# A change to a kernel

A Trainium2 kernel in raw Bass. Each change is traced through the code before it is run; then its result is given, and at the end why.

## The inputs

The reference program's inputs, by name, type and shape:

~~~text
x: float32 [32, 128, 2048]
cond_128: float32 [32, 128]
fside_S_0: float32 [128]
L0_cond_weight: float32 [128, 32, 9]
L0_cond_c_weight: float32 [128, 128]
L1_cond_W0: float32 [128, 128]
L1_cond_b0: float32 [128]
L1_cond_W1: float32 [128, 128]
L1_cond_b1: float32 [128]
L1_cond_W2: float32 [128, 8]
L1_cond_b2: float32 [8]
L1_cond_weight: float32 [8, 128, 128, 1]
L1_cond_bias_k: float32 [8, 128]
L2_cond_W0: float32 [128, 128]
L2_cond_b0: float32 [128]
L2_cond_W1: float32 [128, 128]
L2_cond_b1: float32 [128]
L2_cond_W2: float32 [128, 8]
L2_cond_b2: float32 [8]
L2_cond_weight: float32 [8, 128, 128, 1]
L2_cond_bias_k: float32 [8, 128]
L3_cond_weight: float32 [128, 32, 9]
L3_cond_c_weight: float32 [128, 128]
~~~

## The kernel

This version passes the check below. Parts that the changes do not touch are left out, as marked.

~~~python
from contextlib import ExitStack
import concourse.bass as bass
from concourse import mybir
F32 = mybir.dt.float32
F32R = mybir.dt.float32r
ALU = mybir.AluOpType
ACT = mybir.ActivationFunctionType
AX = mybir.AxisListType
N, C, L = 32, 128, 2048
G = 4
GC = C // G
TAPS, PAD = 9, 4
PH = C // GC
S = L // PH
JB = 3
SLOTS = PH * JB + PH - 1
FIRST = PH - 1
K = 8
# ... lines 19 to 25 stand in the diff
        def sb(name, shape, dt=F32):
            return ctx.enter_context(nc.sbuf_tensor(name, shape, dt))
        def sem(name):
            return ctx.enter_context(nc.semaphore(name))
        x_in = [sb(f"x_in{i}", [C, L]) for i in range(2)]
        x_phase = sb("x_phase", [C, PH, S])
        x_tap = sb("x_tap", [C, G, S])
        x_hi = [sb(f"x_hi{i}", [C, G, S + 2], F32R) for i in range(2)]
        x_lo = [sb(f"x_lo{i}", [C, G, S + 2], F32R) for i in range(2)]
        y_tap = sb("y_tap", [C, G, S])
        y_phase = sb("y_phase", [C, PH, S])
        y_hi = sb("y_hi", [C, PH, S], F32R)
        y_lo = sb("y_lo", [C, PH, S], F32R)
        z_phase = sb("z_phase", [C, PH, S])
        z_tap = sb("z_tap", [C, G, S])
        z_hi = [sb(f"z_hi{i}", [C, G, S + 2], F32R) for i in range(2)]
        z_lo = [sb(f"z_lo{i}", [C, G, S + 2], F32R) for i in range(2)]
        out_sb = [sb(f"out_sb{i}", [C, L]) for i in range(2)]
        taps0_hi = sb("taps0_hi", [C, JB, G, C], F32R)
        taps0_lo = sb("taps0_lo", [C, JB, G, C], F32R)
        taps3_hi = sb("taps3_hi", [C, JB, G, C], F32R)
        taps3_lo = sb("taps3_lo", [C, JB, G, C], F32R)
        mix1_w = sb("mix1_w", [C, K, C])
        mix2_wT = sb("mix2_wT", [C, K, C])
        mat1 = sb("mat1", [C, C])
        mat2T = sb("mat2T", [C, C])
        acc1 = sb("acc1", [C, C])
# ... lines 53 to 93 stand in the diff
        ps = ctx.enter_context(nc.psum_tensor("ps", [C, 8, 512], F32))
        conv_w_in = [sem(f"conv_w_in{l}") for l in range(2)]
# ... lines 96 to 101 stand in the diff
        ident_step = sem("ident_step")
        padded_step = [sem(f"padded_step{l}") for l in range(2)]
        windows_cut = [sem(f"windows_cut{l}") for l in range(2)]
        windows_done = [sem(f"windows_done{l}") for l in range(2)]
        taps_hi_done = [sem(f"taps_hi_done{l}") for l in range(2)]
        taps_lo_done = [sem(f"taps_lo_done{l}") for l in range(2)]
        condT_psum = sem("condT_psum")
        condT_done = sem("condT_done")
# ... lines 110 to 116 stand in the diff
        max_done = sem("max_done")
        exp_done = sem("exp_done")
        att_step = sem("att_step")
# ... lines 120 to 128 stand in the diff
        x_loaded = [sem(f"x_loaded{i}") for i in range(2)]
        x_phased = sem("x_phased")
        x_relaid = sem("x_relaid")
        x_split = sem("x_split")
        conv0_done = sem("conv0_done")
        y_evac = sem("y_evac")
        y_relaid = sem("y_relaid")
        y_split = sem("y_split")
        mats_step = sem("mats_step")
        cur_done = sem("cur_done")
        prod_done = sem("prod_done")
        prod_split = sem("prod_split")
        mix_done = sem("mix_done")
        z_evac = sem("z_evac")
        z_relaid = sem("z_relaid")
        z_split = sem("z_split")
        conv3_done = sem("conv3_done")
        bias_done = sem("bias_done")
        out_evac = sem("out_evac")
        out_stored = [sem(f"out_stored{i}") for i in range(2)]
        block = ctx.enter_context(nc.Block())
        def wait(eng, s, value):
            if not isinstance(value, int) or value > 0:
                eng.wait_ge(s, value)
        class Step:
            def __init__(self, half, parity):
# ... lines 155 to 165 stand in the diff
            with eng.Fori(LOOP[0], LOOP[1]) as half:
                one(Step(half, 0))
                one(Step(half, 1))
# ... lines 169 to 186 stand in the diff
                    sp.dma_start(x_tap[:, g, :], x_phase[GC * g:GC * g + GC, :, :]).then_inc(x_relaid, DMA)
            def relay_y(t):
                read, written = count(2 * t.i), [count(G * t.i + g + 1) for g in range(G)]
                wait(sp, y_split, read)
                for g in range(G):
                    wait(sp, y_evac, written[g])
                    sp.dma_start(y_phase[GC * g:GC * g + GC, :, :], y_tap[:, g, :]).then_inc(y_relaid, DMA)
            def relay_z(t):
                written, read = count(2 * t.i), count(2 * (t.i - 1))
                wait(sp, z_evac, written)
                wait(sp, z_split, read)
# ... lines 198 to 232 stand in the diff
            pool.wait_ge(ident_step, 1)
            pool.affine_select(out=ident[:, :], in_=ident[:, :], compare_op=ALU.not_equal, fill=1.0, base=0,
# ... lines 235 to 242 stand in the diff
            def phase_x(t, d):
                b = t.i + d
                act.wait_ge(x_loaded[t.par(d)], DMA * (t.pair(d) + 1))
                wait(act, x_relaid, RELAY * b)
                act.activation(x_phase[:, :, :], x_in[t.par(d)][:, :].rearrange("c (s p) -> c p s", p=PH),
# ... lines 248 to 275 stand in the diff
                wait(act, out_stored[t.par(0)], DMA * t.pair(-2))
                o = out_sb[t.par(0)][:, :].rearrange("c (s p) -> c p s", p=PH)
                for g in range(G):
                    act.wait_ge(conv3_done, G * b + g + 1)
                    for q in range(PH):
# ... lines 281 to 371 stand in the diff
                    for l, (w, mat, acc) in enumerate(((mix1_w, mat1, acc1), (mix2_wT, mat2T, acc2))):
                        src, dst = (acc, mat) if k % 2 else (mat, acc)
                        if k:
                            dve.wait_ge(mats_step, 2 * K * b + 2 * (k - 1) + l + 1)
                        dve.scalar_tensor_tensor(out=dst[:, :], in0=w[:, k, :], scalar=cur[:, K * l + k:K * l + k + 1],
# ... lines 377 to 437 stand in the diff
                    dve.tensor_copy(srep[:, :, q, :], side_in.rearrange("d (g o) -> d g o", g=G))\
# ... lines 439 to 464 stand in the diff
                dve.wait_ge(att_step, 2 * l + 1)
                dve.tensor_scalar(att[l], att_exp[l], att_inv[l], None, ALU.mult).then_inc(att_step, 1)
            dve.wait_ge(att_step, 4)
            dve.tensor_tensor(out=spread[:, :, :],
                              in0=soft[:, 16:32].rearrange("n (a k) -> n a k", a=1).to_broadcast([N, N, 2 * K]),
                              in1=ident[0:N, 0:N].rearrange("n (m a) -> n m a", a=1).to_broadcast([N, N, 2 * K]),
                              op=ALU.mult).then_inc(spread_done, 1)
# ... lines 472 to 490 stand in the diff
                n = 0
                for j in range(JB):
                    for w, a in ((w_hi, hi), (w_hi, lo), (w_lo, hi)):
                        last = pe.matmul(ps[:, bank, :], w[:, j, g, :], a[:, g, j:j + S], start=(n == 0),
                                         stop=(n == 3 * JB - 1))
                        n += 1
# ... lines 497 to 504 stand in the diff
                conv_tile(g, g, x_hi[t.par(0)], x_lo[t.par(0)], taps0_hi, taps0_lo, conv0_done)
# ... lines 506 to 512 stand in the diff
                        wait(pe, out_evac, G * PH * (b - 1))
                    if q == 2 and t.has(0):
                        pe.wait_ge(y_evac, G * t.i + 2)
                    for n, (w, a) in enumerate(((prod_hi, y_hi), (prod_hi, y_lo), (prod_lo, y_hi))):
# ... lines 517 to 532 stand in the diff
                        wait(pe, out_evac, G * PH * b)
                    if g == 2 and t.has(-1):
# ... lines 535 to 557 stand in the diff
                    o = ps[:, 7, 256 + 128 * l + N * g:256 + 128 * l + N * g + N]
                    pe.matmul(o, ctx_rep[l][:, 128 * g:128 * g + 128], condT, start=True, stop=False)
                    last = pe.matmul(o, side_rep[l][:, 128 * g:128 * g + 128], ones[0:1, 0:N], start=False, stop=True)
# ... lines 561 to 567 stand in the diff
                    at = 64 + 32 * (2 * m + l)
                    last = pe.matmul(ps[:, 6, at:at + 32], mlp_w[l][m], condT if m == 0 else hid[l][0],
                                     start=True, stop=True)
                last.then_inc(hidden_psum, 1)
            def logits():
                pe.wait_ge(hidden_done, 4)
                for l in range(2):
                    o = ps[0:N, 6, 192 + K * l:192 + K * l + K]
                    pe.matmul(o, hid[l][1], key_w[l], start=True, stop=False)
                    last = pe.matmul(o, ones[0:1, 0:N], key_b[l], start=False, stop=True)
                last.then_inc(logits_psum, 1)
            pe.wait_ge(ident_step, 3)
            pe.wait_ge(cond_arrived, DMA)
# ... lines 581 to 625 stand in the diff
        'L1_cond_bias_k', 'L2_cond_W0', 'L2_cond_b0', 'L2_cond_W1', 'L2_cond_b1', 'L2_cond_W2', 'L2_cond_b2',
        'L2_cond_weight', 'L2_cond_bias_k', 'L3_cond_weight', 'L3_cond_c_weight']
def kernel(**inputs):
    import numpy as _np
    import concourse.bacc as _bacc
    from concourse import mybir as _mybir
    from concourse.bass_utils import run_bass_kernel_spmd as _run
    nc = _bacc.Bacc("TRN2", target_bir_lowering=False, num_devices=1)
    arrays, a = {}, {}
    for name in _INS:
        v = _np.ascontiguousarray(inputs[name])
        if v.ndim == 4:
            v = v.reshape(v.shape[:3])
        arrays[f"in_{name}"] = v
        a[name] = nc.dram_tensor(f"in_{name}", v.shape, _mybir.dt.from_np(v.dtype), kind="ExternalInput").ap()
    out = nc.dram_tensor("out", (N, C, L), F32, kind="ExternalOutput").ap()
    mixes = [[a[f"L{l}_cond_{n}"] for n in ("W0", "b0", "W1", "b1", "W2", "b2", "weight", "bias_k")] for l in (1, 2)]
# ... lines 643 to 646 left out
~~~

## The check

Each version is built for the chip and then run in the instruction-level simulator with its race detector on. The run must end, and the outputs must be finite and agree with the reference within bounds. A version can fail by a data race, a semaphore race, a deadlock, NaN or inf, wrong values, a read of memory that it has not written, or a refusal by the build. The simulator fills memory that was never written with NaN and refuses most reads of bytes that still belong to an earlier tile.

## Change 1, to the kernel above

~~~diff
--- before.py
+++ after.py
@@ -19,7 +19,8 @@
 D = 128
 DMA = 16
 RELAY = G * DMA
-TAB = 2 * K + 2
+ATT = 2 * K
+BIAS = 2 * G + 1
 def conditioned_residual_kernel(nc, x, cond, side, conv0_w, ctx0_w, mix1, mix2, conv3_w, ctx3_w, out):
     ctx = ExitStack()
     with ctx:
@@ -53,41 +54,41 @@
         acc2 = sb("acc2", [C, C])
         prod_hi = sb("prod_hi", [C, C], F32R)
         prod_lo = sb("prod_lo", [C, C], F32R)
-        mix_tab = sb("mix_tab", [C, N, TAB])
-        mix_cur = [sb(f"mix_cur{i}", [C, TAB]) for i in range(2)]
-        mix_bias = [sb(f"mix_bias{i}", [C, 1]) for i in range(2)]
-        bias_tab = sb("bias_tab", [C, N + 2, 2 * G])
-        bias_cur = [sb(f"bias_cur{i}", [C, 2 * G]) for i in range(2)]
+        att_tab = sb("att_tab", [C, N, ATT])
+        att_cur = [sb(f"att_cur{i}", [C, ATT]) for i in range(2)]
+        agg = sb("agg", [C, 2, N])
+        bias_tab = sb("bias_tab", [C, N + 2, BIAS])
+        bias_cur = [sb(f"bias_cur{i}", [C, BIAS]) for i in range(2)]
         ident = sb("ident", [C, C])
         ones = sb("ones", [GC, C])
-        z0 = z_tap[:, :, :].rearrange("c g s -> c (g s)")
-        padded3 = z0[:, 0:GC * SLOTS].rearrange("o (c k) -> o c k", k=SLOTS)
-        conv3_in = z0[:, 512:512 + GC * TAPS].rearrange("o (c k) -> o c k", k=TAPS)
-        padded0 = z0[:, 1024:1024 + GC * SLOTS].rearrange("o (c k) -> o c k", k=SLOTS)
-        conv0_in = z0[:, 1536:1536 + GC * TAPS].rearrange("o (c k) -> o c k", k=TAPS)
-        windows = z_phase[:, :, :].rearrange("c p s -> c (p s)")[:, 0:JB * PH * C]\
-            .rearrange("o (j q m) -> o j q m", j=JB, q=PH)
-        o0 = out_sb[0]
-        ctx_in = [o0[:, 128 * l:128 * l + 128] for l in range(2)]
-        ctx_rep = [o0[:, 256 + 512 * l:256 + 512 * l + 512] for l in range(2)]
-        cond_in = o0[0:N, 1280:1408]
-        condT = o0[:, 1408:1440]
-        side_in = o0[0:1, 1440:1568]
-        o1 = out_sb[1]
-        side_rep = [o1[0:1, 512 * l:512 * l + 512] for l in range(2)]
+        o0, o1 = out_sb[0], out_sb[1]
+        padded0 = o0[:, 0:GC * SLOTS].rearrange("o (c k) -> o c k", k=SLOTS)
+        conv0_in = o0[:, 480:480 + GC * TAPS].rearrange("o (c k) -> o c k", k=TAPS)
+        padded3 = o0[:, 768:768 + GC * SLOTS].rearrange("o (c k) -> o c k", k=SLOTS)
+        conv3_in = o0[:, 1248:1248 + GC * TAPS].rearrange("o (c k) -> o c k", k=TAPS)
+        side_rep = [o0[0:1, 1536:2048], z_phase[0:1, 3, :]]
+        windows = [b[:, :, :].rearrange("c p s -> c (p s)")[:, 0:JB * PH * C]
+                   .rearrange("o (j q m) -> o j q m", j=JB, q=PH) for b in (z_phase, z_tap)]
+        z3 = z_tap[:, 3, :]
+        ctx_in = [z3[:, 128 * l:128 * l + 128] for l in range(2)]
+        condT = z3[:, 256:256 + N]
+        cond_in = z3[0:N, 288:416]
+        ctx_rep = [o1[:, 512 * l:512 * l + 512] for l in range(2)]
+        side_in = sb("side_in", [1, C])[:, :]
         mlp_w = [[o1[:, 1024 + 256 * l + 128 * m:1152 + 256 * l + 128 * m] for m in range(2)] for l in range(2)]
         mlp_b = [[o1[:, 1536 + 2 * l + m:1537 + 2 * l + m] for m in range(2)] for l in range(2)]
         key_w = [o1[:, 1544 + K * l:1544 + K * l + K] for l in range(2)]
         key_b = [o1[0:1, 1560 + K * l:1560 + K * l + K] for l in range(2)]
         bias_k = [o1[0:K, 1576 + 128 * l:1704 + 128 * l] for l in range(2)]
-        hid = [[o1[:, 1832 + 64 * l + 32 * m:1864 + 64 * l + 32 * m] for m in range(2)] for l in range(2)]
+        hid = [[o1[:, 1832 + 32 * (2 * l + m):1864 + 32 * (2 * l + m)] for m in range(2)] for l in range(2)]
+        mixed_terms = o0[:, 0:N * K].rearrange("c (n k) -> c n k", k=K)
+        mixed_sum = o0[:, 480:480 + N]
         soft = sb("soft", [N, 64])
         att_exp = [soft[:, K * l:K * l + K] for l in range(2)]
         att = [soft[:, 16 + K * l:16 + K * l + K] for l in range(2)]
         att_max = [soft[:, 32 + l:33 + l] for l in range(2)]
         att_sum = [soft[:, 34 + l:35 + l] for l in range(2)]
         att_inv = [soft[:, 36 + l:37 + l] for l in range(2)]
-        attT = [soft[0:K, 0:1]] * 2
         attT_sb = sb("attT_sb", [K, 2, N])
         spread = sb("spread", [N, N, 2 * K])
         mix2_in = y_phase[:, :, :].rearrange("c p s -> c (p s)")[:, 0:K * C].rearrange("o (k i) -> o k i", i=C)
@@ -96,6 +97,7 @@
         ctx_w_in = [sem(f"ctx_w_in{l}") for l in range(2)]
         cond_arrived = sem("cond_arrived")
         side_arrived = sem("side_arrived")
+        mlp_w_arrived = sem("mlp_w_arrived")
         mlp_arrived = sem("mlp_arrived")
         mix1_arrived = sem("mix1_arrived")
         mix2_arrived = sem("mix2_arrived")
@@ -110,7 +112,7 @@
         ctxT_psum = [sem(f"ctxT_psum{l}") for l in range(2)]
         ctx_rep_done = [sem(f"ctx_rep_done{l}") for l in range(2)]
         bias_psum = [sem(f"bias_psum{l}") for l in range(2)]
-        bias_tab_done = [sem(f"bias_tab_done{l}") for l in range(2)]
+        bias_tab_done = sem("bias_tab_done")
         hidden_psum = sem("hidden_psum")
         hidden_done = sem("hidden_done")
         logits_psum = sem("logits_psum")
@@ -120,9 +122,12 @@
         spread_done = sem("spread_done")
         attT_psum = sem("attT_psum")
         attT_done = sem("attT_done")
-        tab_psum = sem("tab_psum")
+        att_tab_psum = sem("att_tab_psum")
+        att_tab_done = sem("att_tab_done")
         agg_psum = sem("agg_psum")
-        mix_tab_done = sem("mix_tab_done")
+        agg_done = sem("agg_done")
+        mixed_psum = sem("mixed_psum")
+        mixed_step = sem("mixed_step")
         mix2T_psum = sem("mix2T_psum")
         mix2T_done = sem("mix2T_done")
         halo_done = sem("halo_done")
@@ -155,11 +160,13 @@
                 self.half, self.parity, self.i = half, parity, 2 * half + parity
             def has(self, d):
                 return not isinstance(self.half, int) or 0 <= self.i + d < N
+            def at(self, i):
+                return isinstance(self.half, int) and self.i == i
             def par(self, d):
                 return (self.parity + d) % 2
             def pair(self, d):
                 return self.half + (self.parity + d) // 2
-        LOOP = (2, (N - 2) // 2)
+        LOOP = (2, (N - 4) // 2)
         def steps(eng, one):
             for i in range(2 * LOOP[0]):
                 one(Step(i // 2, i % 2) if i else first)
@@ -169,18 +176,22 @@
             for i in range(2 * LOOP[1], N + 2):
                 one(Step(i // 2, i % 2))
         first = Step(0, 0)
+        def window_bank(l, j):
+            return (j, (4, 5, 7)[j])[l]
+        def x_splits(b):
+            return 2 * (b + G)
         @block.sync
         def _(sp):
             def count(value):
-                return value if isinstance(value, int) else sp.snap(value)
+                return value if isinstance(value, int) else sp.snap(sp.to_reg(value))
             def load_x(t, d):
-                b = count(t.i + d)
-                read = count(t.i + d - 1)
+                b, read = count(t.i + d), count(t.i + d - 1)
                 src = x[b]
                 wait(sp, x_phased, read)
                 sp.dma_start(x_in[t.par(d)][:, :], src).then_inc(x_loaded[t.par(d)], DMA)
             def relay_x(t, d):
-                written, read = count(t.i + d + 1), count(2 * (t.i + d))
+                b = t.i + d
+                written, read = count(b + 1), 0 if t is first and d == 0 else count(x_splits(b - 1))
                 wait(sp, x_split, read)
                 wait(sp, x_phased, written)
                 for g in range(G):
@@ -198,35 +209,54 @@
                 for g in range(G):
                     sp.dma_start(z_tap[:, g, :], z_phase[GC * g:GC * g + GC, :, :]).then_inc(z_relaid, DMA)
             def store(t):
-                b = count(t.i - 2)
-                written = count(G * PH * (t.i - 1))
+                b, written = count(t.i - 3), count(G * PH * (t.i - 2))
                 dst = out[b]
                 wait(sp, out_evac, written)
-                sp.dma_start(dst, out_sb[t.par(0)][:, :]).then_inc(out_stored[t.par(0)], DMA)
+                sp.dma_start(dst, out_sb[t.par(-3)][:, :]).then_inc(out_stored[t.par(-3)], DMA)
             def one(t):
-                if t.has(2):
-                    load_x(t, 2)
                 if t.has(1):
                     relay_x(t, 1)
+                if t.has(3):
+                    load_x(t, 3)
+                if t.has(-3):
+                    store(t)
                 if t.has(0):
                     relay_y(t)
                 if t.has(-1):
                     relay_z(t)
-                if t.has(-2):
-                    store(t)
-            sp.dma_start(x_in[0][:, :], x[0]).then_inc(x_loaded[0], DMA)
-            sp.dma_start(mlp_w[0][0], mix1[0]).then_inc(mlp_arrived, DMA)
-            sp.dma_start(mlp_w[1][0], mix2[0]).then_inc(mlp_arrived, DMA)
-            sp.dma_start(mlp_w[0][1], mix1[2]).then_inc(mlp_arrived, DMA)
-            sp.dma_start(mlp_w[1][1], mix2[2]).then_inc(mlp_arrived, DMA)
+            sp.dma_start(conv0_in, conv0_w).then_inc(conv_w_in[0], DMA)
+            load_x(first, 0)
+            load_x(first, 1)
             relay_x(first, 0)
-            load_x(first, 1)
+            load_x(first, 2)
             sp.dma_start(mix1_w[:, :, :], mix1[6].rearrange("k o i -> o k i")).then_inc(mix1_arrived, DMA)
-            sp.dma_start(mix2_in, mix2[6].rearrange("k o i -> o k i")).then_inc(mix2_arrived, DMA)
             sp.wait_ge(mix2T_psum, 2)
             steps(sp, one)
+            b = N - 1
+            for g in range(G):
+                sp.wait_ge(out_evac, G * PH * b + PH * (g + 1))
+                sp.dma_start(out[b, GC * g:GC * g + GC, :], out_sb[b % 2][GC * g:GC * g + GC, :])\
+                  .then_inc(out_stored[b % 2], DMA)
             sp.wait_ge(out_stored[0], DMA * (N // 2))
-            sp.wait_ge(out_stored[1], DMA * (N // 2))
+            sp.wait_ge(out_stored[1], DMA * (N // 2 - 1 + G))
+        def pad_taps(eng, l, src, dst):
+            eng.memset(dst, 0.0).then_inc(padded_step[l], 1)
+            eng.wait_ge(conv_w_in[l], DMA)
+            eng.wait_ge(padded_step[l], 1)
+            eng.tensor_copy(dst[:, :, FIRST:FIRST + TAPS], src).then_inc(padded_step[l], 1)
+            eng.wait_ge(ident_step, 2)
+            eng.wait_ge(padded_step[l], 2)
+            for g in range(G):
+                r = slice(GC * g, GC * g + GC)
+                eng.tensor_tensor(out=dst[r, :, FIRST + PAD], in0=dst[r, :, FIRST + PAD],
+                                  in1=ident[r, GC * g:GC * g + GC], op=ALU.add).then_inc(padded_step[l], 1)
+        def cut_windows(eng, l, src):
+            eng.wait_ge(padded_step[l], 2 + G)
+            for j in range(JB):
+                for q in range(PH):
+                    a = PH * (j - 1) - q + PAD + FIRST
+                    eng.tensor_copy(windows[l][:, j, q, :].rearrange("o (c p) -> o c p", p=PH), src[:, :, a:a + PH])\
+                       .then_inc(windows_cut[l], 1)
         @block.gpsimd
         def _(pool):
             pool.memset(ident[:, :], 0.0).then_inc(ident_step, 1)
@@ -235,8 +265,16 @@
                                pattern=[[-1, C]], channel_multiplier=1).then_inc(ident_step, 1)
             pool.memset(ones[:, :], 1.0).then_inc(ident_step, 1)
             pool.memset(bias_tab[:, :, :], 0.0).then_inc(ident_step, 1)
+            for l, m in enumerate((mix1, mix2)):
+                pool.dma_start(mlp_b[l][0], m[1].rearrange("(c a) -> c a", a=1)).then_inc(mlp_arrived, DMA)
+                pool.dma_start(mlp_b[l][1], m[3].rearrange("(c a) -> c a", a=1)).then_inc(mlp_arrived, DMA)
+                pool.dma_start(key_w[l], m[4]).then_inc(mlp_arrived, DMA)
+                pool.dma_start(key_b[l], m[5].rearrange("(a k) -> a k", a=1)).then_inc(mlp_arrived, DMA)
+                pool.dma_start(bias_k[l], m[7]).then_inc(mlp_arrived, DMA)
             for buf in x_hi + x_lo + z_hi + z_lo:
                 pool.memset(buf[:, :, 0:S + 2:S + 1].bitcast(F32), 0.0).then_inc(halo_done, 1)
+            pad_taps(pool, 1, conv3_in, padded3)
+            cut_windows(pool, 1, padded3)
         HALOS = 8
         @block.scalar
         def _(act):
@@ -248,28 +286,26 @@
                                ACT.Copy).then_inc(x_phased, 1)
             def copy_bias(t):
                 wait(act, y_evac, G * (t.i - 1))
+                wait(act, z_evac, 2 * (t.i - 2))
                 wait(act, out_evac, G * PH * (t.i - 3))
                 act.activation(bias_cur[t.par(0)][:, :], bias_tab[:, t.i, :], ACT.Copy).then_inc(bias_done, 1)
             def evac_y(t, g):
                 b = t.i
+                if g == 0:
+                    act.wait_ge(bias_done, b + 1)
+                    wait(act, y_relaid, RELAY * b)
                 act.wait_ge(conv0_done, G * b + g + 1)
                 act.activation(y_tap[:, g, :], ps[:, g, :], ACT.Identity,
                                bias=bias_cur[t.par(0)][:, g:g + 1]).then_inc(y_evac, 1)
-            def evac_ys(t):
-                b = t.i
-                act.wait_ge(bias_done, b + 1)
-                wait(act, y_relaid, RELAY * b)
-                for g in range(G):
-                    evac_y(t, g)
             def evac_z(t):
                 b = t.i - 1
+                act.wait_ge(bias_done, t.i + 1)
                 wait(act, z_relaid, RELAY * b)
-                act.wait_ge(prod_split, 3 * b + 3)
                 for h in range(2):
                     act.wait_ge(mix_done, PH * b + 2 * h + 2)
                     bank = 4 if h == 0 else 0
                     act.activation(z_phase[:, 2 * h:2 * h + 2, :], ps[:, bank:bank + 2, :], ACT.Identity,
-                                   bias=mix_bias[t.par(-1)][:, :]).then_inc(z_evac, 1)
+                                   bias=bias_cur[t.par(0)][:, 2 * G:BIAS]).then_inc(z_evac, 1)
             def evac_out(t):
                 b = t.i - 2
                 act.wait_ge(bias_done, t.i + 1)
@@ -281,91 +317,88 @@
                         act.activation(o[GC * g:GC * g + GC, q, :], ps[GC * q:GC * q + GC, 2 + g, :], ACT.Identity,
                                        bias=bias_cur[t.par(0)][GC * q:GC * q + GC, G + g:G + g + 1])\
                            .then_inc(out_evac, 1)
+            def taps_high(l, j):
+                hi, view = ((taps0_hi, "r g (o q) -> r g q o"), (taps3_hi, "r g (q o) -> r g q o"))[l]
+                act.wait_ge(windows_done[l], j + 1)
+                act.activation(hi[:, j, :, :].rearrange(view, q=PH),
+                               ps[:, window_bank(l, j), :].rearrange("r (q g o) -> r g q o", q=PH, g=G), ACT.Copy)\
+                   .then_inc(taps_hi_done[l], 1)
+            def gelus(m):
+                act.wait_ge(hidden_psum, m + 1)
+                for l in range(2):
+                    act.activation(hid[l][m], ps[:, 6, 64 + 32 * (2 * m + l):96 + 32 * (2 * m + l)], ACT.Gelu,
+                                   bias=mlp_b[l][m]).then_inc(hidden_done, 1)
             def one(t):
                 if t is not first:
                     copy_bias(t)
-                if t.has(1):
-                    phase_x(t, 1)
-                if t.has(0) and t is not first:
-                    evac_ys(t)
+                    for g in range(G):
+                        if t.has(0):
+                            evac_y(t, g)
+                        if g == 1 and t.has(2):
+                            phase_x(t, 2)
+                        if g < JB and t.at(1):
+                            taps_high(1, g)
                 if t.has(-1):
                     evac_z(t)
                 if t.has(-2):
                     evac_out(t)
-            act.dma_start(conv0_in, conv0_w).then_inc(conv_w_in[0], DMA)
             act.dma_start(cond_in, cond).then_inc(cond_arrived, DMA)
             act.dma_start(ctx_in[0], ctx0_w).then_inc(ctx_w_in[0], DMA)
             act.dma_start(side_in, side.rearrange("(a c) -> a c", a=1)).then_inc(side_arrived, DMA)
-            for l, m in enumerate((mix1, mix2)):
-                act.dma_start(mlp_b[l][0], m[1].rearrange("(c a) -> c a", a=1)).then_inc(mlp_arrived, DMA)
-                act.dma_start(mlp_b[l][1], m[3].rearrange("(c a) -> c a", a=1)).then_inc(mlp_arrived, DMA)
-                act.dma_start(key_w[l], m[4]).then_inc(mlp_arrived, DMA)
-                act.dma_start(key_b[l], m[5].rearrange("(a k) -> a k", a=1)).then_inc(mlp_arrived, DMA)
-                act.dma_start(bias_k[l], m[7]).then_inc(mlp_arrived, DMA)
+            act.dma_start(mlp_w[0][0], mix1[0]).then_inc(mlp_w_arrived, DMA)
+            act.dma_start(mlp_w[1][0], mix2[0]).then_inc(mlp_w_arrived, DMA)
+            phase_x(first, 0)
+            act.dma_start(ctx_in[1], ctx3_w).then_inc(ctx_w_in[1], DMA)
+            act.dma_start(mlp_w[0][1], mix1[2]).then_inc(mlp_w_arrived, DMA)
+            act.dma_start(mlp_w[1][1], mix2[2]).then_inc(mlp_w_arrived, DMA)
+            act.dma_start(mix2_in, mix2[6].rearrange("k o i -> o k i")).then_inc(mix2_arrived, DMA)
             act.dma_start(conv3_in, conv3_w).then_inc(conv_w_in[1], DMA)
-            act.dma_start(ctx_in[1], ctx3_w).then_inc(ctx_w_in[1], DMA)
-            phase_x(first, 0)
             for j in range(JB):
-                act.wait_ge(windows_done[0], j + 1)
-                act.activation(taps0_hi[:, j, :, :].rearrange("r g (o q) -> r g q o", q=PH),
-                               ps[:, j, :].rearrange("r (q g o) -> r g q o", q=PH, g=G), ACT.Copy)\
-                   .then_inc(taps_hi_done[0], 1)
-            act.wait_ge(bias_tab_done[0], 1)
+                taps_high(0, j)
+            gelus(0)
+            phase_x(first, 1)
+            gelus(1)
+            act.wait_ge(bias_tab_done, 2)
             copy_bias(first)
-            act.wait_ge(bias_done, 1)
-            for m in range(2):
-                act.wait_ge(hidden_psum, m + 1)
-                for l in range(2):
-                    act.activation(hid[l][m], ps[:, 6, 64 + 32 * (2 * m + l):96 + 32 * (2 * m + l)], ACT.Gelu,
-                                   bias=mlp_b[l][m]).then_inc(hidden_done, 1)
-                evac_y(first, m)
+            evac_y(first, 0)
             act.wait_ge(max_done, 2)
             for l in range(2):
                 act.activation(att_exp[l], ps[0:N, 6, 192 + K * l:192 + K * l + K], ACT.Exp,
                                bias=att_max[l], accum_out=att_sum[l]).then_inc(exp_done, 1)
+            evac_y(first, 1)
             evac_y(first, 2)
-            evac_y(first, 3)
-            for j in range(JB):
-                act.wait_ge(windows_done[1], j + 1)
-                act.activation(taps3_hi[:, j, :, :].rearrange("r g (q o) -> r g q o", q=PH),
-                               ps[:, j, :].rearrange("r (q g o) -> r g q o", q=PH, g=G), ACT.Copy)\
-                   .then_inc(taps_hi_done[1], 1)
             for h in range(2):
                 act.wait_ge(mix2T_psum, h + 1)
                 act.activation(mix2_wT[:, 4 * h:4 * h + 4, :].rearrange("i k o -> i (k o)"), ps[:, 4 + h, :],
                                ACT.Copy).then_inc(mix2T_done, 1)
-            act.wait_ge(bias_tab_done[1], 1)
+            evac_y(first, 3)
+            phase_x(first, 2)
+            act.wait_ge(bias_tab_done, 3)
             steps(act, one)
         @block.vector
         def _(dve):
+            def split(done, before, hi, lo, src):
+                dve.tensor_copy(hi, src).then_inc(done, 1)
+                dve.wait_ge(done, before + 1)
+                dve.tensor_tensor(out=lo, in0=src, in1=hi.bitcast(F32), op=ALU.subtract).then_inc(done, 1)
             def split_x(t, d):
                 b, p = t.i + d, t.par(d)
                 dve.wait_ge(x_relaid, RELAY * (b + 1))
                 wait(dve, conv0_done, G * (b - 1))
-                dve.tensor_copy(x_hi[p][:, :, 1:S + 1], x_tap[:, :, :]).then_inc(x_split, 1)
-                dve.wait_ge(x_split, 2 * b + 1)
-                dve.tensor_tensor(out=x_lo[p][:, :, 1:S + 1], in0=x_tap[:, :, :],
-                                  in1=x_hi[p][:, :, 1:S + 1].bitcast(F32), op=ALU.subtract).then_inc(x_split, 1)
+                split(x_split, x_splits(b - 1), x_hi[p][:, :, 1:S + 1], x_lo[p][:, :, 1:S + 1], x_tap[:, :, :])
             def split_y(t):
                 b = t.i
                 dve.wait_ge(y_relaid, RELAY * (b + 1))
                 wait(dve, mix_done, PH * b)
-                dve.tensor_copy(y_hi[:, :, :], y_phase[:, :, :]).then_inc(y_split, 1)
-                dve.wait_ge(y_split, 2 * b + 1)
-                dve.tensor_tensor(out=y_lo[:, :, :], in0=y_phase[:, :, :], in1=y_hi[:, :, :].bitcast(F32),
-                                  op=ALU.subtract).then_inc(y_split, 1)
+                split(y_split, 2 * b, y_hi[:, :, :], y_lo[:, :, :], y_phase[:, :, :])
             def split_z(t):
                 b, p = t.i - 2, t.par(-2)
                 dve.wait_ge(z_relaid, RELAY * (b + 1))
                 wait(dve, conv3_done, G * (b - 1))
-                dve.tensor_copy(z_hi[p][:, :, 1:S + 1], z_tap[:, :, :]).then_inc(z_split, 1)
-                dve.wait_ge(z_split, 2 * b + 1)
-                dve.tensor_tensor(out=z_lo[p][:, :, 1:S + 1], in0=z_tap[:, :, :],
-                                  in1=z_hi[p][:, :, 1:S + 1].bitcast(F32), op=ALU.subtract).then_inc(z_split, 1)
+                split(z_split, 2 * b, z_hi[p][:, :, 1:S + 1], z_lo[p][:, :, 1:S + 1], z_tap[:, :, :])
             def mix_matrices(t):
-                b, cur = t.i, mix_cur[t.par(0)]
-                wait(dve, prod_split, 3 * (b - 1))
-                dve.tensor_copy(cur[:, :], mix_tab[:, b, :]).then_inc(cur_done, 1)
+                b, cur = t.i, att_cur[t.par(0)]
+                dve.tensor_copy(cur[:, :], att_tab[:, b, :]).then_inc(cur_done, 1)
                 dve.wait_ge(cur_done, b + 1)
                 wait(dve, prod_done, b)
                 for k in range(K):
@@ -377,61 +410,39 @@
                                                  in1=(src if k else ident)[:, :], op0=ALU.mult, op1=ALU.add)\
                            .then_inc(mats_step, 1)
             def split_product(t):
-                b = t.i
+                b = t.i - 1
                 dve.wait_ge(prod_done, b + 1)
                 wait(dve, mix_done, PH * b)
-                dve.tensor_copy(prod_hi[:, :], ps[:, 6, 0:C]).then_inc(prod_split, 1)
-                dve.wait_ge(prod_split, 3 * b + 1)
-                dve.tensor_tensor(out=prod_lo[:, :], in0=ps[:, 6, 0:C], in1=prod_hi[:, :].bitcast(F32),
-                                  op=ALU.subtract).then_inc(prod_split, 1)
-                wait(dve, z_evac, 2 * (b - 1))
-                dve.tensor_tensor(out=mix_bias[t.par(0)][:, :], in0=ps[:, 6, C:C + 1],
-                                  in1=mix_cur[t.par(0)][:, TAB - 1:TAB], op=ALU.add).then_inc(prod_split, 1)
+                split(prod_split, 2 * b, prod_hi[:, :], prod_lo[:, :], ps[:, 6, 0:C])
             def one(t):
-                if t.has(-2):
+                if t.has(-1) and not t.has(0):
+                    split_product(t)
+                if t.has(-2) and not t.at(N + 1):
                     split_z(t)
+                if t.has(1):
+                    split_x(t, 1)
+                if t.has(-1) and t.has(0):
+                    split_product(t)
+                if t.at(1):
+                    taps_low(1)
                 if t.has(0):
                     mix_matrices(t)
-                if t.has(1):
-                    split_x(t, 1)
-                if t.has(0):
                     split_y(t)
-                    split_product(t)
-            def pad_taps(l, src, dst):
-                dve.memset(dst, 0.0).then_inc(padded_step[l], 1)
-                dve.wait_ge(conv_w_in[l], DMA)
-                dve.wait_ge(padded_step[l], 1)
-                dve.tensor_copy(dst[:, :, FIRST:FIRST + TAPS], src).then_inc(padded_step[l], 1)
-                if l == 0:
-                    dve.wait_ge(ident_step, 2)
-                dve.wait_ge(padded_step[l], 2)
-                for g in range(G):
-                    r = slice(GC * g, GC * g + GC)
-                    dve.tensor_tensor(out=dst[r, :, FIRST + PAD], in0=dst[r, :, FIRST + PAD],
-                                      in1=ident[r, GC * g:GC * g + GC], op=ALU.add).then_inc(padded_step[l], 1)
-            def cut_windows(l, src):
-                dve.wait_ge(padded_step[l], 2 + G)
-                if l == 1:
-                    dve.wait_ge(windows_done[0], JB)
-                for j in range(JB):
-                    for q in range(PH):
-                        a = PH * (j - 1) - q + PAD + FIRST
-                        dve.tensor_copy(windows[:, j, q, :].rearrange("o (c p) -> o c p", p=PH), src[:, :, a:a + PH])\
-                           .then_inc(windows_cut[l], 1)
-            def taps_low(l, hi, lo, order):
+            def taps_low(l):
+                hi, lo, view = ((taps0_hi, taps0_lo, "r g (o q) -> r g q o"),
+                                (taps3_hi, taps3_lo, "r g (q o) -> r g q o"))[l]
                 for j in range(JB):
                     dve.wait_ge(taps_hi_done[l], j + 1)
-                    dve.tensor_tensor(out=lo[:, j, :, :].rearrange(order, q=PH),
-                                      in0=ps[:, j, :].rearrange("r (q g o) -> r g q o", q=PH, g=G),
-                                      in1=hi[:, j, :, :].rearrange(order, q=PH).bitcast(F32), op=ALU.subtract)\
+                    dve.tensor_tensor(out=lo[:, j, :, :].rearrange(view, q=PH),
+                                      in0=ps[:, window_bank(l, j), :].rearrange("r (q g o) -> r g q o", q=PH, g=G),
+                                      in1=hi[:, j, :, :].rearrange(view, q=PH).bitcast(F32), op=ALU.subtract)\
                        .then_inc(taps_lo_done[l], 1)
             def bias_columns(l):
                 view = "d (g o q) -> d g q o" if l == 0 else "d (g q o) -> d g q o"
                 rep = ctx_rep[l].rearrange(view, g=G, q=PH)
                 srep = side_rep[l].rearrange(view, g=G, q=PH)
                 dve.wait_ge(ctxT_psum[l], 1)
-                if l == 0:
-                    dve.wait_ge(side_arrived, DMA)
+                dve.wait_ge(side_arrived, DMA)
                 for q in range(PH):
                     dve.tensor_copy(rep[:, :, q, :], ps[:, 7, 128 * l:128 * l + 128].rearrange("d (g o) -> d g o", g=G))\
                        .then_inc(ctx_rep_done[l], 1)
@@ -439,26 +450,27 @@
                        .then_inc(ctx_rep_done[l], 1)
             def bias_table(l):
                 dve.wait_ge(bias_psum[l], 1)
-                if l == 0:
-                    dve.wait_ge(ident_step, 4)
+                dve.wait_ge(ident_step, 4)
                 dve.tensor_copy(bias_tab[:, 2 * l:2 * l + N, G * l:G * l + G],
                                 ps[:, 7, 256 + 128 * l:384 + 128 * l].rearrange("c (g n) -> c n g", g=G))\
-                   .then_inc(bias_tab_done[l], 1)
-            pad_taps(0, conv0_in, padded0)
-            cut_windows(0, padded0)
+                   .then_inc(bias_tab_done, 1)
+            pad_taps(dve, 0, conv0_in, padded0)
+            cut_windows(dve, 0, padded0)
             dve.wait_ge(condT_psum, 1)
             dve.tensor_copy(condT, ps[:, 6, 0:N]).then_inc(condT_done, 1)
+            dve.wait_ge(halo_done, HALOS)
+            taps_low(0)
+            for g in range(G):
+                dve.wait_ge(x_relaid, RELAY)
+                split(x_split, 2 * g, x_hi[0][:, g, 1:S + 1], x_lo[0][:, g, 1:S + 1], x_tap[:, g, :])
             bias_columns(0)
-            taps_low(0, taps0_hi, taps0_lo, "r g (o q) -> r g q o")
             bias_table(0)
-            dve.wait_ge(halo_done, HALOS)
-            split_x(first, 0)
-            pad_taps(1, conv3_in, padded3)
-            cut_windows(1, padded3)
             dve.wait_ge(logits_psum, 1)
             for l in range(2):
                 dve.tensor_reduce(out=att_max[l], in_=ps[0:N, 6, 192 + K * l:192 + K * l + K], axis=AX.X, op=ALU.max,
                                   negate=True).then_inc(max_done, 1)
+            bias_columns(1)
+            bias_table(1)
             for l in range(2):
                 dve.wait_ge(exp_done, l + 1)
                 dve.reciprocal(att_inv[l], att_sum[l]).then_inc(att_step, 1)
@@ -472,19 +484,33 @@
             dve.wait_ge(attT_psum, 1)
             dve.tensor_copy(attT_sb[:, :, :], ps[0:K, 6, 256:320].rearrange("k (l n) -> k l n", l=2))\
                .then_inc(attT_done, 1)
-            dve.wait_ge(tab_psum, 1)
-            dve.tensor_copy(mix_tab[:, :, 0:2 * K], ps[:, 3, :].rearrange("c (n k) -> c n k", n=N))\
-               .then_inc(mix_tab_done, 1)
+            split_x(first, 1)
+            dve.wait_ge(att_tab_psum, 1)
+            dve.tensor_copy(att_tab[:, :, :], ps[:, 0, :].rearrange("c (n k) -> c n k", n=N)).then_inc(att_tab_done, 1)
             dve.wait_ge(agg_psum, 1)
-            dve.tensor_copy(mix_tab[:, :, 2 * K:TAB], ps[:, 6, 320:384].rearrange("c (l n) -> c n l", l=2))\
-               .then_inc(mix_tab_done, 1)
-            bias_columns(1)
-            taps_low(1, taps3_hi, taps3_lo, "r g (q o) -> r g q o")
-            bias_table(1)
-            dve.wait_ge(mix_tab_done, 2)
+            dve.tensor_copy(agg[:, :, :], ps[:, 6, 320:384].rearrange("c (l n) -> c l n", l=2)).then_inc(agg_done, 1)
+            dve.wait_ge(mixed_psum, 1)
+            dve.wait_ge(att_tab_done, 1)
+            dve.tensor_tensor(out=mixed_terms, in0=ps[:, 7, 0:N * K].rearrange("c (k n) -> c n k", k=K),
+                              in1=att_tab[:, :, K:2 * K], op=ALU.mult).then_inc(mixed_step, 1)
+            dve.wait_ge(mixed_step, 1)
+            dve.tensor_reduce(out=mixed_sum, in_=mixed_terms, axis=AX.X, op=ALU.add).then_inc(mixed_step, 1)
+            dve.wait_ge(agg_done, 1)
+            for l in range(2):
+                dve.wait_ge(mixed_step, 2 + l)
+                dve.tensor_tensor(out=mixed_sum if l == 0 else bias_tab[:, 1:N + 1, 2 * G], in0=mixed_sum,
+                                  in1=agg[:, l, :], op=ALU.add).then_inc(mixed_step if l == 0 else bias_tab_done, 1)
             dve.wait_ge(mix1_arrived, DMA)
             dve.wait_ge(mix2T_done, 2)
-            steps(dve, one)
+            mix_matrices(first)
+            split_y(first)
+            steps(dve, lambda t: None if t is first else one(t))
+            b = N - 1
+            for g in range(G):
+                dve.wait_ge(z_relaid, RELAY * (b + 1))
+                if g == 0:
+                    dve.wait_ge(conv3_done, G * (b - 1))
+                split(z_split, 2 * (b + g), z_hi[b % 2][:, g, 1:S + 1], z_lo[b % 2][:, g, 1:S + 1], z_tap[:, g, :])
         @block.tensor
         def _(pe):
             def conv_tile(g, bank, hi, lo, w_hi, w_lo, done):
@@ -497,8 +523,10 @@
                 last.then_inc(done, 1)
             def conv0_tile(t, g):
                 b = t.i
-                if g == 0:
-                    pe.wait_ge(x_split, 2 * b + 2)
+                if t is first:
+                    pe.wait_ge(x_split, 2 * (g + 1))
+                elif g == 0:
+                    pe.wait_ge(x_split, x_splits(b))
                     wait(pe, z_evac, 2 * (b - 1))
                 if g == 2:
                     wait(pe, out_evac, G * PH * (b - 3) + 2 * PH)
@@ -506,7 +534,7 @@
             def mix(t):
                 b = t.i - 1
                 pe.wait_ge(y_split, 2 * b + 2)
-                pe.wait_ge(prod_split, 3 * b + 2)
+                pe.wait_ge(prod_split, 2 * b + 2)
                 for q in range(PH):
                     bank = (4, 5, 0, 1)[q]
                     if q == 0:
@@ -517,16 +545,17 @@
                         last = pe.matmul(ps[:, bank, :], w[:, :], a[:, q, :], start=(n == 0), stop=(n == 2))
                     last.then_inc(mix_done, 1)
             def product(t):
-                b = t.i
+                b = t.i - 1
                 pe.wait_ge(mats_step, 2 * K * (b + 1))
-                wait(pe, prod_split, 3 * b)
-                pe.matmul(ps[:, 6, 0:C], mat1[:, :], mat2T[:, :], start=True, stop=True)
-                pe.matmul(ps[:, 6, C:C + 1], mat2T[:, :], mix_cur[t.par(0)][:, 2 * K:2 * K + 1], start=True, stop=True)\
-                  .then_inc(prod_done, 1)
+                wait(pe, prod_split, 2 * b)
+                pe.matmul(ps[:, 6, 0:C], mat1[:, :], mat2T[:, :], start=True, stop=True).then_inc(prod_done, 1)
             def conv3(t):
                 b = t.i - 2
-                pe.wait_ge(z_split, 2 * b + 2)
+                if not t.at(N + 1):
+                    pe.wait_ge(z_split, 2 * b + 2)
                 for g in range(G):
+                    if t.at(N + 1):
+                        pe.wait_ge(z_split, 2 * (b + g + 1))
                     if g == 0 and t.has(0):
                         pe.wait_ge(y_evac, G * t.i + 4)
                     if g == 0 and not t.has(0):
@@ -535,23 +564,29 @@
                         pe.wait_ge(z_evac, 2 * (b + 1) + 1)
                     conv_tile(g, 2 + g, z_hi[t.par(0)], z_lo[t.par(0)], taps3_hi, taps3_lo, conv3_done)
             def one(t):
-                if t.has(0) and t is not first:
-                    for g in range(G):
+                for g in range(G):
+                    if t.has(0) and t is not first:
                         conv0_tile(t, g)
+                        if t.at(1) and g < JB:
+                            tap_windows(1, g)
+                    if g == 1 and t.has(-1):
+                        product(t)
+                if t.at(1):
+                    pe.wait_ge(taps_lo_done[1], JB)
                 if t.has(-1):
                     mix(t)
-                if t.has(0):
-                    product(t)
                 if t.has(-2):
                     conv3(t)
-            def tap_windows(l):
-                for j in range(JB):
-                    pe.wait_ge(windows_cut[l], PH * (j + 1))
-                    if l == 1:
-                        pe.wait_ge(y_evac, min(j + 1, G))
-                    for q in range(PH):
-                        last = pe.transpose(ps[:, j, 128 * q:128 * q + 128], windows[:, j, q, :], ident[:, :])
-                    last.then_inc(windows_done[l], 1)
+            def tap_windows(l, j):
+                pe.wait_ge(windows_cut[l], PH * (j + 1))
+                if l == 1 and j == 0:
+                    pe.wait_ge(mix2T_done, 2)
+                if l == 1 and j == 2:
+                    pe.wait_ge(bias_tab_done, 3)
+                for q in range(PH):
+                    last = pe.transpose(ps[:, window_bank(l, j), 128 * q:128 * q + 128], windows[l][:, j, q, :],
+                                        ident[:, :])
+                last.then_inc(windows_done[l], 1)
             def conv_bias(l):
                 pe.wait_ge(ctx_rep_done[l], 2 * PH)
                 for g in range(G):
@@ -561,7 +596,8 @@
                 last.then_inc(bias_psum[l], 1)
             def hidden(m):
                 if m == 0:
-                    pe.wait_ge(mlp_arrived, 14 * DMA)
+                    pe.wait_ge(mlp_w_arrived, 4 * DMA)
+                    pe.wait_ge(mlp_arrived, 10 * DMA)
                 else:
                     pe.wait_ge(hidden_done, 2)
                 for l in range(2):
@@ -581,45 +617,46 @@
             pe.transpose(ps[:, 6, 0:N], cond_in, ident[0:N, 0:N]).then_inc(condT_psum, 1)
             pe.wait_ge(ctx_w_in[0], DMA)
             pe.transpose(ps[:, 7, 0:128], ctx_in[0], ident[:, :]).then_inc(ctxT_psum[0], 1)
-            tap_windows(0)
+            for j in range(JB):
+                tap_windows(0, j)
             pe.wait_ge(condT_done, 1)
-            conv_bias(0)
-            pe.wait_ge(taps_hi_done[0], JB)
+            hidden(0)
             pe.wait_ge(taps_lo_done[0], JB)
-            pe.wait_ge(halo_done, HALOS)
-            hidden(0)
             conv0_tile(first, 0)
             hidden(1)
+            conv_bias(0)
             conv0_tile(first, 1)
             logits()
-            conv0_tile(first, 2)
+            pe.wait_ge(ctx_w_in[1], DMA)
+            pe.wait_ge(bias_tab_done, 1)
+            pe.transpose(ps[:, 7, 128:256], ctx_in[1], ident[:, :]).then_inc(ctxT_psum[1], 1)
             pe.wait_ge(mix2_arrived, DMA)
             for h in range(2):
                 for k in range(4):
                     last = pe.transpose(ps[:, 4 + h, 128 * k:128 * k + 128], mix2_in[:, 4 * h + k, :], ident[:, :])
                 last.then_inc(mix2T_psum, 1)
-            conv0_tile(first, 3)
-            pe.wait_ge(ctx_w_in[1], DMA)
-            pe.wait_ge(bias_tab_done[0], 1)
-            pe.transpose(ps[:, 7, 128:256], ctx_in[1], ident[:, :]).then_inc(ctxT_psum[1], 1)
+            conv0_tile(first, 2)
+            conv_bias(1)
             pe.wait_ge(att_step, 4)
             for l in range(2):
                 last = pe.transpose(ps[0:K, 6, 256 + N * l:256 + N * l + N], att[l], ident[0:N, 0:N])
             last.then_inc(attT_psum, 1)
             pe.wait_ge(spread_done, 1)
-            pe.wait_ge(y_evac, G)
-            pe.matmul(ps[:, 3, :], ones[0:N, :], spread[:, :, :].rearrange("n m k -> n (m k)"), start=True, stop=True)\
-              .then_inc(tab_psum, 1)
+            pe.wait_ge(y_evac, 1)
+            pe.matmul(ps[:, 0, :], ones[0:N, :], spread[:, :, :].rearrange("n m k -> n (m k)"), start=True, stop=True)\
+              .then_inc(att_tab_psum, 1)
+            conv0_tile(first, 3)
             pe.wait_ge(attT_done, 1)
             for l in range(2):
                 last = pe.matmul(ps[:, 6, 320 + N * l:320 + N * l + N], bias_k[l], attT_sb[:, l, :], start=True, stop=True)
             last.then_inc(agg_psum, 1)
-            tap_windows(1)
-            conv_bias(1)
-            pe.wait_ge(taps_hi_done[1], JB)
-            pe.wait_ge(taps_lo_done[1], JB)
-            pe.wait_ge(mix_tab_done, 2)
-            pe.wait_ge(bias_tab_done[1], 1)
+            pe.wait_ge(agg_done, 1)
+            pe.wait_ge(mix2T_done, 2)
+            pe.wait_ge(bias_tab_done, 2)
+            for k in range(K):
+                last = pe.matmul(ps[:, 7, N * k:N * k + N], mix2_wT[:, k, :], agg[:, 0, :], start=True, stop=True)
+            last.then_inc(mixed_psum, 1)
+            pe.wait_ge(att_tab_done, 1)
             steps(pe, one)
 _INS = ['x', 'cond_128', 'fside_S_0', 'L0_cond_weight', 'L0_cond_c_weight',
         'L1_cond_W0', 'L1_cond_b0', 'L1_cond_W1', 'L1_cond_b1', 'L1_cond_W2', 'L1_cond_b2', 'L1_cond_weight',
~~~

### Trace

1. The hunks, in order.
 - Constants: `TAB` becomes `ATT`=16 and `BIAS`=9.
 - SBUF: `mix_tab`, `mix_cur` and `mix_bias` become `att_tab`, `att_cur`, `agg` and a ninth `bias_tab` column. Setup scratch moves among `out_sb`, `z_phase` and `z_tap`.
 - Semaphores: `mlp_w_arrived`, `att_tab_*`, `agg_done` and `mixed_*` are new; `bias_tab_done` becomes one semaphore counting to 3.
 - `Step.at` is new, `LOOP` is (2,14), and `window_bank` and `x_splits` are new.
 - SP: stores run one step later, loads one earlier, and the last store is cut in four.
 - Pool: takes the small DMAs and the conv3 taps.
 - ACT: `phase_x` moves to two steps ahead, `evac_y` is reordered, and tap set 1 moves into step 1.
 - DVE: x batch 0 and z batch 31 are split per group; the product split moves to the next step.
 - PE: the attention table moves from bank 3 to bank 0, tap windows 1 go to banks 4, 5 and 7, and several waits leave the setup.

2. Scratch layout. `SLOTS`=15, so `padded0` is `o0` 0:480, `conv0_in` 480:768, `padded3` 768:1248, `conv3_in` 1248:1536 and `side_rep[0]` 1536:2048. In `o1`, `hid` runs 1832:1960. `windows[1]` is `z_tap` 0:1536 and `z3` is the fourth 512. `mixed_terms` overlays `padded0`, whose readers finished before `windows_cut[0]` let PE and then ACT move. These regions do not collide.

3. Loop ends. Static steps are 0 to 3, the loop covers 4 to 27, and 28 to 33 close. Step 27 loads x 30 and step 28 loads 31. Step 33 stores 30 and the tail stores 31 in four pieces. Odd stores are 15+4=19, equal to `N // 2 - 1 + G`.

4. x counts. Batch 0 makes 8 increments and each later batch 2, so `x_splits(0)`=8, `x_splits(1)`=10, `x_splits(31)`=70. Batch 0 waits `2 * g + 1` after each copy. For z batch 31, `split` starts at 2*(31+g) and PE waits 2*(31+g+1), i.e. 64 to 70. Both agree.

5. Does the setup deadlock at `act.wait_ge(bias_tab_done, 2)`? DVE's `bias_table(1)` needs `conv_bias(1)`, which PE reaches after `conv0_tile(first, 2)` and `logits()`. Logits need `hidden_done` 4, and both `gelus` precede the ACT wait. The `max_done` path does not need `copy_bias`. The third increment needs `split_x(first, 1)`, hence `relay_x(first,1)`, which needs `x_phased` 2 and `mix2T_psum` 2; neither depends on ACT's wait for 3. No cycle appears.

6. `bias_tab` bytes. `copy_bias(first)` reads row 0. The mixed write covers rows 1 to 32, column 8, and later rows are read only after ACT waits for 3. The memset is ordered by `dve.wait_ge(ident_step, 4)`.

7. A middle step, t=10. PE needs x 10, split by DVE in step 9. `product` uses matrices 9 from DVE step 9. `mix` needs `prod_split` 20, which DVE step 10 makes after z 8 and x 11; both were relaid without needing `mix` 9. `phase_x(t,2)` needs x 11 relaid, which SP does first in step 10. The order is consistent.

8. Banks 6 and 7 in setup. Bank 6 passes through `condT_done`, `hidden_done`, `max_done`, `att_step` 4, `attT_done` and `agg_done`. Bank 7 passes through `ctx_rep_done`, `bias_tab_done` 1, then 2, then 3 before `tap_windows(1, 2)`. Each change of owner has a wait.

9. Banks 0 to 3 between batch 0 and batch 1. The old code had `pe.wait_ge(y_evac, G)` before the table matmul; the new line is `pe.wait_ge(y_evac, 1)`, which frees only bank 0. The table is then released by `pe.wait_ge(att_tab_done, 1)`. Who frees banks 1, 2 and 3 before step 1's `conv0_tile(t, g)` writes them?

10. Banks 1 and 2. ACT's setup order is `evac_y(first, 1)`, `evac_y(first, 2)`, the two copies incrementing `mix2T_done`, then `evac_y(first, 3)`. PE does `pe.wait_ge(mix2T_done, 2)` before the mixed matmuls. The Trainium skill's PSUM page states that ScalarE's queue is strict FIFO, so these two reads precede that count.

11. Bank 3. `evac_y(first, 3)` reads `ps[:, 3, :]` after `conv0_done` 4 and increments `y_evac` to 4, after `mix2T_done`. PE, after `conv0_tile(first, 3)`, waits on `attT_done`, `agg_done`, `mix2T_done`, `bias_tab_done` 2 and `att_tab_done`. Step 1 adds:
 - g=0: `x_split` 10; `z_evac` 2*(1-1)=0 is skipped. `tap_windows(1, 0)` waits `windows_cut[1]` 4 and `mix2T_done` 2.
 - g=1: `windows_cut[1]` 8, then `product` with `mats_step` 16; `prod_split` 0 is skipped.
 - g=2: `out_evac` 16*(-2)+8 is negative and skipped. Then `windows_cut[1]` 12 and `bias_tab_done` 3.
 - g=3: no wait. `conv_tile(3, 3, ...)` writes bank 3 at once.

12. Could one of these carry `y_evac` 4 indirectly? `x_split` 10 comes from `split_x(first, 1)`, which rests on `x_relaid` 128 and `x_phased` 2; `phase_x(first, 1)` precedes all evacuations, and only `phase_x(first, 2)` follows `evac_y(first, 3)`. `mats_step` 16 comes from `mix_matrices(first)`, before `split_y(first)`, the first DVE instruction resting on `y_relaid` and so on `y_evac` 4. `bias_tab_done` 3 rests on PE and earlier DVE work. `windows_cut[1]` comes from Pool. None carries it. PE's next waits on ACT's step 1, `taps_lo_done[1]` and `y_evac` 6 in `mix`, come after the g loop.

13. The two accesses are a ScalarE read and a TensorE write of the same bytes in bank 3, on all partitions. ACT probably finishes first in time, since PE has much work between, but nothing makes PE wait. The same skill page says the hardware neither arbitrates nor stalls such a pair.

14. From step 2 the gap is absent: `conv0_tile` at t=2 waits `z_evac` 2, and ACT's `evac_z` at step 1 follows all four `evac_y`. Only the seam between setup and step 1 is open. The banks waited on in the partly printed `mix` and `conv3` come after this write, so those lines cannot close it.

15. Forecast. Counts, scratch and setup order hold together, with no deadlock found. The one fault is the weakened `y_evac` wait, which leaves batch 1's conv0 write of bank 3 unordered with batch 0's fourth evacuation. Values would probably be right in the simulated timing, so the race detector should be what reports it: a data race.

Verdict before the run: it fails with a data race (chance of passing: 12 in 100).

### Result

The version failed with a data race.

~~~text
PsumBankConflict: PSUM bank conflict (core 0): PE WRITE(ps) and the earlier Activation READ(ps) both use PSUM bank 3, partitions 0-31, and nothing orders them: the earlier instruction is Activation instruction #28 and engine PE is only synchronized with Activation instructions through #27.
Prior Instruction I-531 : ACT Activation wait:S[conv0_done]>=4 out=[dt.float32@y_tap_set+1536:[[2048, 128], [1, 512]]] in=[dt.float32@ps_set+1536:[[4096, 128], [1, 512]], dt.float32@bias_cur0_set+3:[[9, 128], [1, 1]], 1, 0] func=ActivationFunctionType.Identity  update:S[y_evac]++1
Current Instruction I-2022 :  PE Matmult out=[dt.float32@ps_set+1536:[[4096, 128], [1, 512]]] in=[dt.float32r@x_hi1_set+1542:[[2056, 128], [1, 512]], dt.float32r@taps0_hi_set+384:[[1536, 128], [1, 128]]] start_tensor_calc=True stop_tensor_calc=False tile_size=(128, 128) tile_position=(0, 0) 
~~~

## Trying a fix

Step 11 found it: I-531, Activation #28, is `evac_y(first, 3)`, reading bank 3; I-2022 is step 1's first matmul in `conv0_tile(t, 3)`. Synchronization through #27 stops one short. PE needs `y_evac` at `G` before `steps`; banks 0 to 2 are already covered.

~~~diff
--- before.py
+++ after.py
@@ -658,4 +658,5 @@
             last.then_inc(mixed_psum, 1)
             pe.wait_ge(att_tab_done, 1)
+            pe.wait_ge(y_evac, G)
             steps(pe, one)
 _INS = ['x', 'cond_128', 'fside_S_0', 'L0_cond_weight', 'L0_cond_c_weight',
~~~

The fourth increment of `y_evac` completes the bank 3 read, so every batch 1 write follows it. `conv0_tile(first, 3)` and both `mix2T_psum` increments precede the wait in PE order, so it adds no cycle. Later increments need `conv0_done` 5, issued after the wait. Early use of bank 0 for the table remains. The main risk is another race in later steps that the first report hid. Chance of passing: 85 in 100.

The patched version passed the check.

The run confirms that the added `pe.wait_ge(y_evac, G)` closes the reported conflict, and no second fault showed; the patched version was not run on a chip. It is a cure: PE now waits for the read itself. It gives up letting step 1's tiles 0 to 2, tap windows and `product` start before `evac_y(first, 3)` ends. A wait in `conv0_tile` for step 1's tile 3 would keep that overlap.

## Why change 1 failed

The deciding rule is the check's, and the Trainium skill's PSUM page agrees: a TensorE write and a ScalarE read of one bank and quadrant need an order between them. The earlier kernel's wait for `G` before the table matmul gave it for all four banks. By that page an overlap raises an error and mostly gives the reader wrong data; whether these two would overlap on a chip was not run.

The trace in hindsight. The forecast was right. Step 9 asked who frees banks 1 to 3, and steps 11 and 12 decided it by listing the PE waits before `conv_tile(3, 3, ...)` and finding none that carries `y_evac` 4.

The failing run bears out step 10: PE's knowledge of ScalarE stops at the second `mix2T_done` copy, which covers banks 1 and 2 but not 3. Step 14's claim that step 2 is already ordered holds in the printed lines, and the patched version passed with an order added at the seam alone. The relays of step 7, and the `mix` and `conv3` that step 14 calls partly printed, stand whole between the kernel and the diff.

To carry over. When the count of a wait is lowered, list every bank or buffer that the old count released, and for each one find what now orders the next conflicting access, directly or through other waits, for example at the seam between setup and the first step.
